# A change to a kernel

A Trainium2 kernel in Tile. Each change is traced through the code before it is run; then its result is given, and at the end why.

## The inputs

From the reference program:

~~~python
kernel_name = 'mk_adj_resnorm_d2_adj_512_70ba11'
def setup_inputs(seed: int = 0):
    np.random.seed(seed)
    _w = jnp.asarray
    def _rec_inputs():
        import jax
        import jax.numpy as jnp
        _gk = jax.random.key(seed)
        x = -0.0005207 + 1.001 * jax.random.normal(jax.random.fold_in(_gk, 1), (64, 256, 512), jnp.float32)
        _a = jax.random.bernoulli(jax.random.fold_in(_gk, 2), 0.0625, (64, 256, 256))
        _a = jnp.logical_or(_a, jnp.eye(256, dtype=bool))
        _af = _a.astype(jnp.float32)
        adj = _af
        _nm = jnp.ones((64, 256), dtype=bool)
        nodemask = _nm
        return x, adj, nodemask
    x, adj, nodemask = _rec_inputs()
    def _L0_gnn_setup():
        import jax, jax.numpy as jnp
        import numpy as np
        N = 4096
        F_IN = 512
        UNITS = 64
        HEADS = 8
        NEG_BIG = -10000000000.0
        key = jax.random.key(seed)
        ks = jax.random.split(key, 7)
        X = jax.random.normal(ks[0], (1, N, F_IN), dtype=jnp.float32)
        A = (jax.random.uniform(ks[1], (1, N, N)) < 0.008).astype(jnp.float32)
        A = jnp.maximum(A, jnp.eye(N, dtype=jnp.float32)[None])
        glorot = lambda k, shp: jax.random.uniform(k, shp, jnp.float32, -1.0, 1.0) * jnp.sqrt(6.0 / (shp[-2] + shp[-1]))
        W = glorot(ks[2], (HEADS, F_IN, UNITS))
        b = jnp.zeros((HEADS, UNITS), dtype=jnp.float32)
        a_self = glorot(ks[3], (HEADS, UNITS, 1))[..., 0]
        a_neigh = glorot(ks[4], (HEADS, UNITS, 1))[..., 0]
        return {'X': X, 'A': A, 'W': W, 'b': b, 'a_self': a_self, 'a_neigh': a_neigh}
    _L0_gnn_all = _L0_gnn_setup()
    _L0_gnn_in = {k: v for k, v in _L0_gnn_all.items() if k in ('W', 'b', 'a_self', 'a_neigh', )}
    del _L0_gnn_all
    def _L1_gnn_setup():
        import jax, jax.numpy as jnp
        import numpy as np
        HEADS = 8
        DIM_HEAD = 64
        LA = 0.33
        LD = 0.33
        LG = 0.33
        key = jax.random.key(seed)
        ks = jax.random.split(key, 6)
        B, N, D = (4, 1024, 512)
        inner = HEADS * DIM_HEAD
        x = jax.random.normal(ks[0], (B, N, D), jnp.float32)
        mask = jax.random.uniform(ks[1], (B, N)) < 0.9
        adjacency_mat = (jax.random.uniform(ks[2], (B, N, N)) < 0.05).astype(jnp.float32)
        distance_mat = jax.random.uniform(ks[3], (B, N, N), jnp.float32) * 5.0
        W_qkv = jax.random.normal(ks[4], (D, inner * 3), jnp.float32) * 0.02
        W_out = jax.random.normal(ks[5], (inner, D), jnp.float32) * 0.02
        b_out = jnp.zeros((D,), jnp.float32)
        return {'x': x, 'mask': mask, 'adjacency_mat': adjacency_mat, 'distance_mat': distance_mat, 'W_qkv': W_qkv, 'W_out': W_out, 'b_out': b_out}
    _L1_gnn_all = _L1_gnn_setup()
    _L1_gnn_in = {k: v for k, v in _L1_gnn_all.items() if k in ('W_qkv', 'W_out', 'b_out', )}
    del _L1_gnn_all
    return {
        "x": x,
        "adj": adj,
        "nodemask": nodemask,
        "L0_gnn_W": _L0_gnn_in["W"],
        "L0_gnn_b": _L0_gnn_in["b"],
        "L0_gnn_a_self": _L0_gnn_in["a_self"],
        "L0_gnn_a_neigh": _L0_gnn_in["a_neigh"],
        "L1_gnn_W_qkv": _L1_gnn_in["W_qkv"],
        "L1_gnn_W_out": _L1_gnn_in["W_out"],
        "L1_gnn_b_out": _L1_gnn_in["b_out"],
    }
~~~

## The kernel

This version passes the check below.

~~~python
from contextlib import ExitStack
import concourse.bass as bass
import concourse.tile as tile
from concourse import mybir
from concourse.masks import make_identity
from concourse._compat import with_exitstack
FT = mybir.dt.float32
U8 = mybir.dt.uint8
AF = mybir.ActivationFunctionType
ALU = mybir.AluOpType
AX = mybir.AxisListType
@with_exitstack
def kernel_body(
    ctx: ExitStack,
    tc: tile.TileContext,
    x: bass.AP,
    adj: bass.AP,
    nodemask: bass.AP,
    w0: bass.AP,
    b0: bass.AP,
    a_self: bass.AP,
    a_neigh: bass.AP,
    w_qkv: bass.AP,
    w_out: bass.AP,
    b_out: bass.AP,
    out: bass.AP,
):
    nc = tc.nc
    P = 128
    NB, N, F = x.shape
    H, _, U = w0.shape
    T = N // P
    C = F // P
    HG = H // 2
    UA = U + 1
    NEG = 1e10
    HIDE = 2.0**100
    TINY = 1e-30
    LA = 0.33
    L_BOTH = 0.33
    EPS = 1e-5
    consts = ctx.enter_context(tc.tile_pool(name="consts", bufs=1))
    io = ctx.enter_context(tc.tile_pool(name="io", bufs=3))
    work = ctx.enter_context(tc.tile_pool(name="work", bufs=2))
    small = ctx.enter_context(tc.tile_pool(name="small", bufs=4))
    dram = ctx.enter_context(
        tc.tile_pool(name="dram", bufs=3, space=bass.MemoryType.DRAM)
    )
    psum = ctx.enter_context(
        tc.tile_pool(name="psum", bufs=2, space=bass.MemoryType.PSUM)
    )
    def ps_tile(shape, tag, name):
        return psum.tile(shape, FT, tag=tag, name=name)
    X, ADJ, MROW = {}, {}, {}
    def load(b):
        X[b] = io.tile([P, T, F], FT, tag="x", name=f"x_{b}", bufs=3)
        nc.sync.dma_start(X[b], x[b].rearrange("(t p) f -> p t f", p=P))
        ADJ[b] = io.tile([P, T, N], FT, tag="adj", name=f"adj_{b}", bufs=3)
        nc.sync.dma_start(ADJ[b], adj[b].rearrange("(t p) n -> p t n", p=P))
        MROW[b] = io.tile([P, N], U8, tag="mask", name=f"mask_{b}", bufs=4)
        nc.sync.dma_start(MROW[b], nodemask[b].partition_broadcast(P))
    load(0)
    w0_sb = consts.tile([P, C, H, U], FT, name="w0_sb")
    for c in range(C):
        nc.sync.dma_start(
            w0_sb[:, c], w0[:, c * P : (c + 1) * P, :].rearrange("h p u -> p h u")
        )
    mask_sb = consts.tile([NB, N], U8, name="mask_sb")
    nc.sync.dma_start(mask_sb, nodemask)
    b0_bc = consts.tile([P, F], FT, name="b0_bc")
    nc.scalar.dma_start(b0_bc, b0.rearrange("h u -> (h u)").partition_broadcast(P))
    bo_bc = consts.tile([P, F], FT, name="bo_bc")
    nc.scalar.dma_start(bo_bc, b_out.partition_broadcast(P))
    wqkv_sb = consts.tile([P, C, 3, H, U], FT, name="wqkv_sb")
    for c in range(C):
        for s in range(3):
            nc.scalar.dma_start(
                wqkv_sb[:, c, s],
                w_qkv[c * P : (c + 1) * P, :].rearrange(
                    "p (h s u) -> p s h u", s=3, u=U
                )[:, s],
            )
    wo_sb = consts.tile([P, C, F], FT, name="wo_sb")
    nc.scalar.dma_start(wo_sb, w_out.rearrange("(c p) f -> p c f", p=P))
    ident = consts.tile([P, P], FT, name="ident")
    make_identity(nc, ident)
    eps = consts.tile([P, 1], FT, name="eps")
    nc.vector.memset(eps, EPS)
    neg = consts.tile([P, 1], FT, name="neg")
    nc.vector.memset(neg, -NEG)
    mhalf = consts.tile([P, T], FT, name="mhalf")
    nc.vector.memset(mhalf, -0.5)
    wa = consts.tile([P, C, 2, H], FT, name="wa")
    for s, a in enumerate((a_self, a_neigh)):
        a_bc = work.tile([P, H, U], FT, tag="oT", name=f"a_bc_{s}", bufs=1)
        nc.sync.dma_start(
            a_bc.rearrange("p h u -> p (h u)"),
            a.rearrange("h u -> (h u)").partition_broadcast(P),
        )
        for c in range(C):
            prod = work.tile([P, H, U], FT, tag="o", name=f"prod_{c}_{s}")
            nc.vector.tensor_mul(prod, w0_sb[:, c], a_bc)
            nc.vector.tensor_reduce(wa[:, c, s], prod, AX.X, ALU.add)
    for c in range(C):
        nc.vector.tensor_scalar_mul(wqkv_sb[:, c, 0], wqkv_sb[:, c, 0], U**-0.5)
    maskf = consts.tile([NB, N], FT, name="maskf")
    nc.vector.tensor_copy(maskf, mask_sb)
    pm = ps_tile([P, T, NB], "tr", "pm")
    for t in range(T):
        nc.tensor.transpose(
            pm[:, t, :], maskf[:, t * P : (t + 1) * P], ident[:NB, :NB]
        )
    hide = consts.tile([P, T, NB], FT, name="hide")
    nc.vector.tensor_scalar(hide, pm, -1.0, HIDE, op0=ALU.add, op1=ALU.mult)
    m33 = consts.tile([P, T, NB], FT, name="m33")
    nc.vector.tensor_scalar_mul(m33, pm, L_BOTH)
    mla = consts.tile([P, T, NB], FT, name="mla")
    nc.vector.tensor_scalar_mul(mla, pm, LA)
    def transposed(src, dst, b, what):
        def one(t):
            pt = ps_tile([P, C, P], "tr", f"pt_{what}_{b}_{t}")
            for c in range(C):
                nc.tensor.transpose(
                    pt[:, c, :], src[:, t, c * P : (c + 1) * P], ident
                )
            nc.scalar.copy(dst[:, :, t * P : (t + 1) * P], pt)
        return one
    def weighted(g, t, weights, v, b, what):
        av = ps_tile([P, HG, UA], "av", f"av_{what}_{b}_{g}_{t}")
        for k in range(HG):
            h = g * HG + k
            for j in range(T):
                nc.tensor.matmul(
                    av[:, k, :],
                    weights[h][:, j, t * P : (t + 1) * P],
                    v[:, j, h, :],
                    start=(j == 0),
                    stop=(j == T - 1),
                )
        return av
    def layernorm(dst, src, b, what):
        mv = small.tile([P, T, 2], FT, tag="mv", name=f"mv_{what}_{b}")
        for t in range(T):
            st = small.tile([P, 6], FT, tag="st", name=f"st_{what}_{b}_{t}")
            nc.vector.bn_stats(st, src[:, t, :])
            nc.vector.bn_aggr(mv[:, t, :], st)
        rstd = small.tile([P, T], FT, tag="rstd", name=f"rstd_{what}_{b}")
        nc.gpsimd.tensor_scalar_add(rstd, mv[:, :, 1], EPS)
        nc.gpsimd.tensor_tensor(rstd, rstd, mhalf, op=ALU.pow)
        for t in range(T):
            nc.vector.tensor_scalar(
                dst[:, t, :],
                src[:, t, :],
                mv[:, t, 0:1],
                rstd[:, t : t + 1],
                ALU.subtract,
                ALU.mult,
            )
    V0, GB, CCOL, AT, CT = {}, {}, {}, {}, {}
    def proj0(b):
        xT = work.tile([P, C, N], FT, tag="xT", name=f"xT_{b}")
        feat = work.tile([P, T, H, U], FT, tag="feat", name=f"feat_{b}", bufs=1)
        V0[b] = work.tile([P, T, H, UA], FT, tag="v0", name=f"v0_{b}")
        GB[b] = work.tile([P, H, N + 1], FT, tag="gb", name=f"gb_{b}")
        AT[b] = work.tile([P, T, N], FT, tag="at", name=f"at_{b}")
        CT[b] = work.tile([P, T, N], FT, tag="ct", name=f"ct_{b}", bufs=3)
        ecol = small.tile([P, T, 2, H], FT, tag="ecol", name=f"ecol_{b}", bufs=2)
        CCOL[b] = small.tile([P, T, H], FT, tag="ccol", name=f"ccol_{b}", bufs=2)
        wcol = small.tile([P, T, H], FT, tag="wcol", name=f"wcol_{b}", bufs=2)
        tr = transposed(X[b], xT, b, "x")
        def adjacency():
            pa = ps_tile([P, T, N], "tr", f"pa_{b}")
            for j in range(T):
                for t in range(T):
                    nc.tensor.transpose(
                        pa[:, j, t * P : (t + 1) * P],
                        ADJ[b][:, t, j * P : (j + 1) * P],
                        ident,
                    )
            far = work.tile([P, T, N], FT, tag="far", name=f"far_{b}", bufs=1)
            nc.scalar.activation(far, pa, AF.Exp, scale=-1.0)
            nc.scalar.activation(AT[b], pa, AF.Exp, bias=neg, scale=NEG)
            nc.vector.tensor_add(CT[b], pa, far)
            mrow = small.tile([P, N], FT, tag="mrow", name=f"mrow_{b}", bufs=2)
            nc.gpsimd.tensor_copy(mrow, MROW[b])
            for j in range(T):
                nc.vector.scalar_tensor_tensor(
                    CT[b][:, j, :],
                    CT[b][:, j, :],
                    m33[:, j, b : b + 1],
                    mrow,
                    op0=ALU.mult,
                    op1=ALU.mult,
                )
            nc.gpsimd.tensor_scalar(
                mrow, mrow, -LA / N, LA / N, op0=ALU.mult, op1=ALU.add
            )
            for j in range(T):
                nc.gpsimd.tensor_add(CT[b][:, j, :], CT[b][:, j, :], mrow)
        def logits():
            pe = ps_tile([P, T, 2 * H], "mm", f"pe_{b}")
            for t in range(T):
                for c in range(C):
                    nc.tensor.matmul(
                        pe[:, t, :],
                        xT[:, c, t * P : (t + 1) * P],
                        wa[:, c].rearrange("p s h -> p (s h)"),
                        start=(c == 0),
                        stop=(c == C - 1),
                    )
            nc.vector.tensor_copy(ecol.rearrange("p t s h -> p t (s h)"), pe)
        def rows():
            pr = ps_tile([H, 2, N], "tr", f"pr_{b}")
            for s in range(2):
                for t in range(T):
                    nc.tensor.transpose(
                        pr[:, s, t * P : (t + 1) * P], ecol[:, t, s, :], ident
                    )
            grow = small.tile([H, N + 1], FT, tag="grow", name=f"grow_{b}", bufs=2)
            nb = small.tile([H, 1], FT, tag="nb", name=f"nb_{b}", bufs=2)
            nc.vector.tensor_reduce(grow[:, N : N + 1], pr[:, 1, :], AX.X, ALU.max)
            nc.vector.tensor_scalar_mul(nb, grow[:, N : N + 1], -0.8)
            nc.scalar.activation(
                grow[:, :N], pr[:, 0, :], AF.Exp, bias=nb, scale=-0.8
            )
            nc.vector.tensor_scalar(
                grow[:, :N], grow[:, :N], 1.0, TINY, op0=ALU.min, op1=ALU.max
            )
            gs = dram.tile([H, N + 1], FT, tag="gs", name=f"gs_{b}")
            nc.sync.dma_start(gs, grow)
            nc.sync.dma_start(
                GB[b].rearrange("p h n -> p (h n)"),
                gs.rearrange("h n -> (h n)").partition_broadcast(P),
            )
            nd = small.tile([P, T, H], FT, tag="nd", name=f"nd_{b}", bufs=2)
            nc.vector.tensor_sub(
                nd,
                ecol[:, :, 1, :],
                GB[b][:, :, N].unsqueeze(1).to_broadcast([P, T, H]),
            )
            nc.scalar.activation(CCOL[b], nd, AF.Exp, scale=0.8)
            nc.scalar.activation(wcol, nd, AF.Exp, scale=0.2)
        def features(t):
            pf = ps_tile([P, F], "mm", f"pf_{b}_{t}")
            for c in range(C):
                nc.tensor.matmul(
                    pf,
                    xT[:, c, t * P : (t + 1) * P],
                    w0_sb[:, c].rearrange("p h u -> p (h u)"),
                    start=(c == 0),
                    stop=(c == C - 1),
                )
            nc.scalar.copy(feat[:, t].rearrange("p h u -> p (h u)"), pf)
            nc.gpsimd.tensor_mul(
                V0[b][:, t, :, :U],
                feat[:, t],
                wcol[:, t, :].unsqueeze(2).to_broadcast([P, H, U]),
            )
            nc.gpsimd.tensor_copy(V0[b][:, t, :, U], wcol[:, t, :])
        return [
            *(lambda t=t: tr(t) for t in range(T)),
            logits,
            adjacency,
            rows,
            *(lambda t=t: features(t) for t in range(T)),
        ]
    X1 = {}
    def attend0(b):
        o = work.tile([P, T, F], FT, tag="o", name=f"o0_{b}")
        X1[b] = io.tile([P, T, F], FT, tag="x1", name=f"x1_{b}", bufs=3)
        pT = {}
        def weights(h):
            pT[h] = work.tile([P, T, N], FT, tag="pT", name=f"pT_{b}_{h}", bufs=6)
            for j in range(T):
                nc.vector.scalar_tensor_tensor(
                    pT[h][:, j, :],
                    GB[b][:, h, :N],
                    CCOL[b][:, j, h : h + 1],
                    AT[b][:, j, :],
                    op0=ALU.max,
                    op1=ALU.mult,
                )
        def values(g, t):
            av = weighted(g, t, pT, V0[b], b, "h0")
            rec = small.tile([P, HG], FT, tag="rec", name=f"rec0_{b}_{g}_{t}")
            nc.vector.reciprocal(rec, av[:, :, U])
            s = slice(g * HG * U, (g + 1) * HG * U)
            nc.vector.tensor_mul(
                o[:, t, s].rearrange("p (h u) -> p h u", u=U),
                av[:, :, :U],
                rec.unsqueeze(2).to_broadcast([P, HG, U]),
            )
            nc.gpsimd.tensor_add(o[:, t, s], o[:, t, s], b0_bc[:, s])
        def end():
            for t in range(T):
                nc.vector.scalar_tensor_tensor(
                    o[:, t, :], o[:, t, :], 0.0, X[b][:, t, :], op0=ALU.max, op1=ALU.add
                )
            layernorm(X1[b], o, b, "l0")
            X.pop(b)
        steps = []
        for g in range(2):
            steps += [lambda h=h: weights(h) for h in range(g * HG, (g + 1) * HG)]
            steps += [lambda g=g, t=t: values(g, t) for t in range(T)]
        return steps + [end]
    QK, V1 = {}, {}
    def proj1(b):
        hT = work.tile([P, C, N], FT, tag="xT", name=f"hT_{b}")
        QK[b] = work.tile([P, HG, 2, N], FT, tag="qk", name=f"qk_{b}")
        V1[b] = work.tile([P, T, H, UA], FT, tag="v1", name=f"v1_{b}")
        tr = transposed(X1[b], hT, b, "h")
        def qk(g):
            pq = ps_tile([P, 2, N], "mm", f"pq_{b}_{g}")
            for s in range(2):
                for c in range(C):
                    nc.tensor.matmul(
                        pq[:, s, :],
                        wqkv_sb[:, c, s, 2 * g : 2 * g + 2, :].rearrange(
                            "p h u -> p (h u)"
                        ),
                        hT[:, c, :],
                        start=(c == 0),
                        stop=(c == C - 1),
                    )
            nc.scalar.copy(QK[b][:, g], pq)
        def values(t):
            pv = ps_tile([P, F], "mm", f"pv_{b}_{t}")
            for c in range(C):
                nc.tensor.matmul(
                    pv,
                    hT[:, c, t * P : (t + 1) * P],
                    wqkv_sb[:, c, 2].rearrange("p h u -> p (h u)"),
                    start=(c == 0),
                    stop=(c == C - 1),
                )
            nc.scalar.copy(
                V1[b][:, t, :, :U], pv.rearrange("p (h u) -> p h u", u=U)
            )
            nc.gpsimd.memset(V1[b][:, t, :, U], 1.0)
        return [
            *(lambda t=t: tr(t) for t in range(T)),
            *(lambda g=g: qk(g) for g in range(HG)),
            *(lambda t=t: values(t) for t in range(T)),
        ]
    def attend1(b):
        o = work.tile([P, T, F], FT, tag="o", name=f"o1_{b}")
        probs = {}
        def scores(g):
            pz = [ps_tile([P, T, N], "sc", f"pz_{b}_{2 * g + r}") for r in range(2)]
            for j in range(T):
                for r in range(2):
                    rows = slice(r * U, (r + 1) * U)
                    nc.tensor.matmul(
                        pz[r][:, j, :],
                        QK[b][rows, g, 1, j * P : (j + 1) * P],
                        QK[b][rows, g, 0, :],
                        start=True,
                        stop=True,
                    )
            for r in range(2):
                p = work.tile([P, T, N], FT, tag="p", name=f"p_{b}_{2 * g + r}", bufs=6)
                for j in range(T):
                    nc.scalar.activation(
                        p[:, j, :],
                        pz[r][:, j, :],
                        AF.Exp,
                        bias=hide[:, j, b : b + 1],
                    )
                probs[2 * g + r] = p
        def values(g, t):
            av = weighted(g, t, probs, V1[b], b, "h1")
            rec = small.tile([P, HG], FT, tag="rec", name=f"rec1_{b}_{g}_{t}")
            nc.vector.tensor_scalar_max(rec, av[:, :, U], TINY)
            nc.vector.reciprocal(rec, rec)
            nc.vector.tensor_scalar_mul(rec, rec, mla[:, t, b : b + 1])
            nc.vector.tensor_mul(
                o[:, t, g * HG * U : (g + 1) * HG * U].rearrange(
                    "p (h u) -> p h u", u=U
                ),
                av[:, :, :U],
                rec.unsqueeze(2).to_broadcast([P, HG, U]),
            )
        def rest(t):
            pc = ps_tile([P, H, U], "mm", f"pcv_{b}_{t}")
            for j in range(T):
                nc.tensor.matmul(
                    pc,
                    CT[b][:, j, t * P : (t + 1) * P],
                    V1[b][:, j, :, :U],
                    start=(j == 0),
                    stop=(j == T - 1),
                )
            nc.vector.tensor_add(
                o[:, t, :], pc.rearrange("p h u -> p (h u)"), o[:, t, :]
            )
        oT = work.tile([P, C, N], FT, tag="oT", name=f"oT_{b}", bufs=1)
        y = io.tile([P, T, F], FT, tag="y", name=f"y_{b}", bufs=2)
        tr = transposed(o, oT, b, "o")
        def residual():
            for t in range(T):
                nc.gpsimd.tensor_add(X1[b][:, t, :], X1[b][:, t, :], bo_bc)
        def project(t):
            po = ps_tile([P, F], "mm", f"po_{b}_{t}")
            for c in range(C):
                nc.tensor.matmul(
                    po,
                    oT[:, c, t * P : (t + 1) * P],
                    wo_sb[:, c, :],
                    start=(c == 0),
                    stop=(c == C - 1),
                )
            nc.vector.tensor_add(X1[b][:, t, :], po, X1[b][:, t, :])
        def end():
            layernorm(y, X1[b], b, "l1")
            nc.sync.dma_start(out[b].rearrange("(t p) f -> p t f", p=P), y)
        return [
            residual,
            lambda: scores(0),
            lambda: scores(1),
            lambda: scores(2),
            lambda: values(0, 0),
            lambda: values(0, 1),
            lambda: scores(3),
            lambda: values(1, 0),
            lambda: values(1, 1),
            *(lambda t=t: rest(t) for t in range(T)),
            *(lambda t=t: tr(t) for t in range(T)),
            *(lambda t=t: project(t) for t in range(T)),
            end,
        ]
    def together(one, two):
        n = len(one) + len(two)
        i = j = 0
        for _ in range(n):
            if j >= len(two) or (i < len(one) and i * len(two) <= j * len(one)):
                one[i]()
                i += 1
            else:
                two[j]()
                j += 1
    if NB > 1:
        load(1)
    together(proj0(0), [])
    for b in range(NB + 1):
        if b + 2 < NB:
            load(b + 2)
        together(
            attend0(b) if b < NB else [],
            proj1(b - 1) if b >= 1 else [],
        )
        together(
            attend1(b - 1) if b >= 1 else [],
            proj0(b + 1) if b + 1 < NB else [],
        )
_INS = [
    "x",
    "adj",
    "nodemask",
    "L0_gnn_W",
    "L0_gnn_b",
    "L0_gnn_a_self",
    "L0_gnn_a_neigh",
    "L1_gnn_W_qkv",
    "L1_gnn_W_out",
    "L1_gnn_b_out",
]
def kernel(**inputs):
    import numpy as _np
    import concourse.bacc as _bacc
    import concourse.tile as _tile
    from concourse import mybir as _mybir
    from concourse.bass_utils import run_bass_kernel_spmd as _run
    nc = _bacc.Bacc("TRN2", target_bir_lowering=False, num_devices=1)
    arrays, args = {}, []
    for name in _INS:
        a = _np.ascontiguousarray(inputs[name])
        if a.dtype == _np.bool_:
            a = a.view(_np.uint8)
        arrays[f"in_{name}_dram"] = a
        args.append(
            nc.dram_tensor(
                f"in_{name}_dram",
                a.shape,
                _mybir.dt.from_np(a.dtype),
                kind="ExternalInput",
            ).ap()
        )
    args.append(
        nc.dram_tensor(
            "out_0_dram", inputs["x"].shape, _mybir.dt.float32, kind="ExternalOutput"
        ).ap()
    )
    with _tile.TileContext(nc) as tc:
        kernel_body(tc, *args)
    r = _run(nc, [arrays], core_ids=[0])
    return r.results[0]["out_0_dram"]
~~~

## The check

Each version is built for the chip and then run in the instruction-level simulator with its race detector on. The run must end, and the outputs must be finite and agree with the reference within bounds. A version can fail by a data race, a semaphore race, a deadlock, NaN or inf, wrong values, a read of memory that it has not written, or a refusal by the build. The simulator fills memory that was never written with NaN and refuses most reads of bytes that still belong to an earlier tile. Tile gives a tile its slot at its first write; tiles of one tag take their slots in the order in which the code first writes them, while other ready work may be reordered; a deadlock over slots is found when the kernel is built.

## Change 1, to the kernel above

~~~diff
--- before.py
+++ after.py
@@ -50,7 +50,7 @@
         tc.tile_pool(name="psum", bufs=2, space=bass.MemoryType.PSUM)
     )
     def ps_tile(shape, tag, name):
-        return psum.tile(shape, FT, tag=tag, name=name)
+        return psum.tile(shape, FT, tag=tag, name=name, bufs=1 if tag == "sc" else 2)
     X, ADJ, MROW = {}, {}, {}
     def load(b):
         X[b] = io.tile([P, T, F], FT, tag="x", name=f"x_{b}", bufs=3)
@@ -258,11 +258,13 @@
             )
             nc.gpsimd.tensor_copy(V0[b][:, t, :, U], wcol[:, t, :])
         return [
-            *(lambda t=t: tr(t) for t in range(T)),
-            logits,
-            adjacency,
-            rows,
-            *(lambda t=t: features(t) for t in range(T)),
+            (0.5, lambda: tr(0)),
+            (0.5, lambda: tr(1)),
+            (1.8, logits),
+            (3.5, lambda: features(0)),
+            (0.5, rows),
+            (0.5, adjacency),
+            (3.5, lambda: features(1)),
         ]
     X1 = {}
     def attend0(b):
@@ -300,9 +302,9 @@
             X.pop(b)
         steps = []
         for g in range(2):
-            steps += [lambda h=h: weights(h) for h in range(g * HG, (g + 1) * HG)]
-            steps += [lambda g=g, t=t: values(g, t) for t in range(T)]
-        return steps + [end]
+            steps += [(0, lambda h=h: weights(h)) for h in range(g * HG, (g + 1) * HG)]
+            steps += [(1.8, lambda g=g, t=t: values(g, t)) for t in range(T)]
+        return steps + [(0, end)]
     QK, V1 = {}, {}
     def proj1(b):
         hT = work.tile([P, C, N], FT, tag="xT", name=f"hT_{b}")
@@ -337,36 +339,32 @@
                 V1[b][:, t, :, :U], pv.rearrange("p (h u) -> p h u", u=U)
             )
             nc.gpsimd.memset(V1[b][:, t, :, U], 1.0)
-        return [
-            *(lambda t=t: tr(t) for t in range(T)),
-            *(lambda g=g: qk(g) for g in range(HG)),
-            *(lambda t=t: values(t) for t in range(T)),
-        ]
-    def attend1(b):
+        steps = [(0.5, lambda t=t: tr(t)) for t in range(T)]
+        steps += [(3.5, lambda g=g: qk(g)) for g in range(HG)]
+        return steps, [(3.5, lambda t=t: values(t)) for t in range(T)]
+    def attend1(b, before):
         o = work.tile([P, T, F], FT, tag="o", name=f"o1_{b}")
+        cv = work.tile([P, T, F], FT, tag="cv", name=f"cv_{b}", bufs=1)
         probs = {}
         def scores(g):
-            pz = [ps_tile([P, T, N], "sc", f"pz_{b}_{2 * g + r}") for r in range(2)]
+            pz = ps_tile([P, 2, T, N], "sc", f"pz_{b}_{g}")
             for j in range(T):
                 for r in range(2):
                     rows = slice(r * U, (r + 1) * U)
                     nc.tensor.matmul(
-                        pz[r][:, j, :],
+                        pz[:, r, j, :],
                         QK[b][rows, g, 1, j * P : (j + 1) * P],
                         QK[b][rows, g, 0, :],
                         start=True,
                         stop=True,
                     )
+            p = work.tile([P, 2, T, N], FT, tag="p", name=f"p_{b}_{g}", bufs=3)
+            for j in range(T):
+                nc.scalar.activation(
+                    p[:, :, j, :], pz[:, :, j, :], AF.Exp, bias=hide[:, j, b : b + 1]
+                )
             for r in range(2):
-                p = work.tile([P, T, N], FT, tag="p", name=f"p_{b}_{2 * g + r}", bufs=6)
-                for j in range(T):
-                    nc.scalar.activation(
-                        p[:, j, :],
-                        pz[r][:, j, :],
-                        AF.Exp,
-                        bias=hide[:, j, b : b + 1],
-                    )
-                probs[2 * g + r] = p
+                probs[2 * g + r] = p[:, r]
         def values(g, t):
             av = weighted(g, t, probs, V1[b], b, "h1")
             rec = small.tile([P, HG], FT, tag="rec", name=f"rec1_{b}_{g}_{t}")
@@ -390,9 +388,9 @@
                     start=(j == 0),
                     stop=(j == T - 1),
                 )
-            nc.vector.tensor_add(
-                o[:, t, :], pc.rearrange("p h u -> p (h u)"), o[:, t, :]
-            )
+            nc.scalar.copy(cv[:, t, :], pc.rearrange("p h u -> p (h u)"))
+        def combine(t):
+            nc.gpsimd.tensor_add(o[:, t, :], o[:, t, :], cv[:, t, :])
         oT = work.tile([P, C, N], FT, tag="oT", name=f"oT_{b}", bufs=1)
         y = io.tile([P, T, F], FT, tag="y", name=f"y_{b}", bufs=2)
         tr = transposed(o, oT, b, "o")
@@ -414,42 +412,46 @@
             layernorm(y, X1[b], b, "l1")
             nc.sync.dma_start(out[b].rearrange("(t p) f -> p t f", p=P), y)
         return [
-            residual,
-            lambda: scores(0),
-            lambda: scores(1),
-            lambda: scores(2),
-            lambda: values(0, 0),
-            lambda: values(0, 1),
-            lambda: scores(3),
-            lambda: values(1, 0),
-            lambda: values(1, 1),
-            *(lambda t=t: rest(t) for t in range(T)),
-            *(lambda t=t: tr(t) for t in range(T)),
-            *(lambda t=t: project(t) for t in range(T)),
-            end,
+            (0, residual),
+            (0.9, lambda: scores(0)),
+            before[0],
+            (0.9, lambda: scores(1)),
+            before[1],
+            (0.9, lambda: scores(2)),
+            (1.8, lambda: values(0, 0)),
+            (1.8, lambda: values(0, 1)),
+            (0.9, lambda: scores(3)),
+            *((1.7, lambda t=t: rest(t)) for t in range(T)),
+            (1.8, lambda: values(1, 0)),
+            (1.8, lambda: values(1, 1)),
+            *((0, lambda t=t: combine(t)) for t in range(T)),
+            *((0.5, lambda t=t: tr(t)) for t in range(T)),
+            *((3.5, lambda t=t: project(t)) for t in range(T)),
+            (0, end),
         ]
-    def together(one, two):
-        n = len(one) + len(two)
-        i = j = 0
-        for _ in range(n):
-            if j >= len(two) or (i < len(one) and i * len(two) <= j * len(one)):
-                one[i]()
-                i += 1
-            else:
-                two[j]()
-                j += 1
+    def together(*streams):
+        at = [0] * len(streams)
+        done = [0.0] * len(streams)
+        whole = [sum(w for w, _ in s) or 1.0 for s in streams]
+        while any(a < len(s) for a, s in zip(at, streams)):
+            k = min(
+                (k for k, s in enumerate(streams) if at[k] < len(s)),
+                key=lambda k: (done[k] + streams[k][at[k]][0] / 2) / whole[k],
+            )
+            weight, step = streams[k][at[k]]
+            step()
+            done[k] += weight
+            at[k] += 1
     if NB > 1:
         load(1)
-    together(proj0(0), [])
+    together(proj0(0))
     for b in range(NB + 1):
         if b + 2 < NB:
             load(b + 2)
+        first, then = proj1(b - 1) if b >= 1 else ([], [])
+        together(attend0(b) if b < NB else [], first)
         together(
-            attend0(b) if b < NB else [],
-            proj1(b - 1) if b >= 1 else [],
-        )
-        together(
-            attend1(b - 1) if b >= 1 else [],
+            attend1(b - 1, then) if b >= 1 else [],
             proj0(b + 1) if b + 1 < NB else [],
         )
 _INS = [
~~~

### Trace

1. The hunks in order.
- `ps_tile`: `bufs=1` for PSUM tag "sc", 2 for "tr", "av", "mm".
- `proj0` list: entries gain weights; the order becomes tr(0), tr(1), logits, features(0), rows, adjacency, features(1). Touches xT, ecol, wcol, feat, V0, GB, CCOL, AT, CT.
- `attend0`: weights only, same order.
- `proj1`: returns two lists; the V1 steps go to `attend1`.
- `attend1`: takes `before`; new tile cv (work, bufs=1); pz becomes one [P, 2, T, N] tile; p becomes [P, 2, T, N] with bufs=3.
- `rest`: ScalarE copies pc to cv; new `combine` adds cv to o on GpSimd.
- `attend1` list: V1 steps between scores, rest before values(1, ·), then combine.
- `together`: weighted merge of streams; the main loop unpacks `first, then`.

2. PSUM size. pz is 2·2·256·4 = 4096 B, two banks, times one buffer = 2 banks. The tags tr, av, mm have tiles of at most 2048 B, two buffers each = 6 banks. The total is 8 of 8. `pz[:, r, j, :]` covers 256 fp32 at byte r·2048 + j·1024, so each matmul stays in one bank. The row tiles r=0 (partitions 0–63) and r=1 (64–127) write different banks, as the Trainium skill's PSUM page requires of row tiles. This closes.

3. The wider Exp. `p[:, :, j, :], pz[:, :, j, :]` reads [128, 2, 256] with a step of 512 elements, across two banks. The Trainium skill's page of advanced details allows one instruction to read several PSUM banks. The bias is `hide[:, j, b : b + 1]`, which depends on j and not on r, so sharing it between two heads is right. `probs[2 * g + r] = p[:, r]` gives [P, T, N], and `weights[h][:, j, ...]` indexes it as before. Four p tiles are needed with three slots: p_3 waits for p_0, whose readers are values(0, 0) and values(0, 1), both written before scores(3). No slot cycle arises.

4. SBUF space grows by cv, 2·512·4 = 4096 B; p stays at 3·4096 = 12288 = 6·2048.
- Consts: 8192 + 256 + 2048 + 2048 + 24576 + 8192 + 512 + 96 (eps, neg, mhalf padded) + 256 + 1024 + 1536 = 48736.
- io: 12288 + 6144 + 1024 + 12288 + 8192 = 39936.
- work: oT 4096, o 8192, xT 8192, feat 4096, v0 8320, gb 16448, at 4096, ct 6144, far 2048, pT 12288, qk 16384, v1 8320, p 12288, cv 4096 = 115008.
- small: mv, st, rstd 384; ecol 256; ccol 128; wcol 128; mrow 2048; grow 2112; nb 64; nd 128; rec 128 = 5376.
- Sum 209056 against about 208 KiB = 212992. It fits, with about 3,800 B to spare.

5. The cv path. `nc.scalar.copy(cv[:, t, :], pc...)` writes for t = 0, 1; `nc.gpsimd.tensor_add(o[:, t, :], o[:, t, :], cv[:, t, :])` reads SBUF only, so GpSimd's lack of PSUM access is not touched. o[:, t] is filled by values(0, t) and values(1, t), both before combine(t), and tr(t) follows combine. The single cv slot is released after combine(1), before the next trip's rest. Closed.

6. V1 order. `before[0]` and `before[1]` write V1[:, 0] and V1[:, 1], ones column included, ahead of values(0, 0) and both rest steps. hT was filled by `first` in the preceding merge. For b = 0, `([], [])` is passed and `attend1` is not called; at b = NB = 64, `attend0` is an empty stream with whole = 1.0. Closed.

7. `together`. Each stream advances only by `at[k] += 1`, so the order inside a stream is the list order whatever the weights. The empty stream never enters the `min` generator. An all-zero `whole` becomes 1.0. The merge ends.

8. Now the `proj0` order, on the first call `together(proj0(0))`, a single stream. Trip 1: tr(0) fills half of xT. Trip 2: tr(1), the other half. Trip 3: logits writes ecol from pe. Trip 4: features(0) forms pf, copies it to feat[:, 0], then issues `nc.gpsimd.tensor_mul(V0[b][:, t, :, :U], feat[:, t], wcol[:, t, :]...)` and `nc.gpsimd.tensor_copy(V0[b][:, t, :, U], wcol[:, t, :])`. Who has written wcol_0 by then?

9. The only writer of wcol is `nc.scalar.activation(wcol, nd, AF.Exp, scale=0.2)`, inside `rows`. That is trip 5. `wcol = small.tile(...)` in `proj0` is a fresh tile per b and carries no data; logits writes ecol, not wcol. In the earlier list rows stood before both features steps. So at trip 4 two GpSimd instructions read wcol[:, 0, :], 8 fp32 per partition, with no write before them.

10. Could reordering rescue it? Dependencies follow the order in which the code writes the accesses: the read comes first, so rows' Exp becomes a write after that read, not its source. A scheduler that honours this cannot place the Exp ahead. Nor can a previous batch supply a value, since b = 0 has no earlier wcol. Moreover a tile gets its slot at its first write, so at the read wcol_0 holds no slot at all. The fault is certain on every schedule. If the read were let through, it would meet unwritten bytes for b = 0 or an earlier tile's bytes later.

11. Remaining reads in the new order: features(1) follows rows, so wcol[:, 1] is good. adjacency after rows needs only ADJ, MROW, m33 and neg; AT and CT are read in the next merge or later. GB and CCOL are complete after rows. These close.

12. Weighing: space, banks and the cv and p rewrites hold. The one fault is features(0) ahead of rows, met in the first batch. The forecast is a read of a tile that nothing has written, seen at the build or at the first GpSimd multiply; a NaN on the way into V0 would be the later sign of the same read.

Verdict before the run: it reads memory that it has not written, or goes out of bounds (chance of passing: 2 in 100).

### Result

The version read memory that it had not written, or went out of bounds.

~~~text
RuntimeError: Attempt to read data for sbuf tensor wcol_0_173 (id: 45) accessed memory that's uninitialized
~~~

## Trying a fix

Steps 8 to 10 already found this: `wcol_0_173` is the `wcol_0` of those steps, batch 0, read by `features(0)` before `rows` writes it. Only the two GpSimd instructions need `wcol`; moving them after `rows` keeps the early matmuls that the change wanted.

~~~diff
--- before.py
+++ after.py
@@ -252,4 +252,5 @@
                 )
             nc.scalar.copy(feat[:, t].rearrange("p h u -> p (h u)"), pf)
+        def scaled(t):
             nc.gpsimd.tensor_mul(
                 V0[b][:, t, :, :U],
@@ -264,6 +265,8 @@
             (3.5, lambda: features(0)),
             (0.5, rows),
+            (0, lambda: scaled(0)),
             (0.5, adjacency),
             (3.5, lambda: features(1)),
+            (0, lambda: scaled(1)),
         ]
     X1 = {}
~~~

Both reads of `wcol` now follow the Exp in `rows`, and each `scaled(t)` follows the copy into `feat[:, t]`. The single `feat` slot is held longer, but its last reader precedes the next batch's first write in the code, so no cycle arises. No space is added. The remaining risk is a fault elsewhere in the change, such as the shared PSUM tile or `cv`, that the first failure hid. Chance of passing: 90 in 100.

The patched version passed the check.

The pass confirms that the order of `wcol` was the fault that stopped the run, and that the early matmul and copy of `features(0)` can stay ahead of `rows`; it was not run on a chip. The patch cures the fault. It gives up only the early placing of the GpSimd scaling. Moving `features(0)` whole below `rows` would also order the reads, but would lose the early matmul too. No hunk of the change was tested alone.

## Why change 1 failed

The rule comes from Tile: dependencies are tracked from the accesses in the order written, so a write that stands later in the code can only wait for an earlier read, never supply it. Before the change, `rows` stood ahead of both `features` steps in the list, and that order alone protected the two reads.

On hardware (not run) the result would be wrong: the code scales V0[:, 0], and fills its denominator column, from whatever bytes SBUF holds there.

The trace in hindsight. Steps 8 to 10 decided it, and the message bears them out.

Step 11 is false where it says adjacency needs "only ADJ, MROW, m33 and neg": its transposes also read `ident`, written earlier by `make_identity`. Its finding stands.

Step 4's sum recounts to 209056, with about 3,800 bytes left.

Step 10's "holds no slot at all" is not settled by the run: the message reports uninitialized memory and says nothing about slots. Its later-batch "earlier tile's bytes" was not reached. The pass of the patched version settles, for the simulator, the doubts over PSUM, cv, p and V1.

To carry over. When steps of a list are reordered for overlap, find for each moved step every tile it reads and check that the step writing that tile still comes earlier, down to the last instructions of the moved step. Check as well that no step reading what the moved step writes now stands ahead of it.
